# A change to a kernel

A Trainium2 kernel in Tile. Each change is traced through the code before it is run; then its result is given, and at the end why.

## The kernel

This version passes the check below. Parts that the changes do not touch are left out, as marked.

~~~python
from contextlib import ExitStack
import concourse.bass as bass
import concourse.tile as tile
from concourse import mybir
from concourse._compat import with_exitstack
F32 = mybir.dt.float32
I32 = mybir.dt.int32
AF = mybir.ActivationFunctionType
ALU = mybir.AluOpType
AX = mybir.AxisListType
P = 128
NEG = -9000000000000000.0
@with_exitstack
def gat_kernel(
    ctx: ExitStack,
    tc: tile.TileContext,
    xT,
    xn,
    xkvT,
    qT,
    adj,
    wsT,
# ... lines 23 to 33 left out
):
    nc = tc.nc
    B, F, N = xT.shape
    NG, L = adj.shape[3], adj.shape[4]
    H, DH = 16, 32
    C = F // P
    HL = P // DH
    NT = N // P
    BM = B * NG
    S = 2 * NG
    W = H * S
    ND = NG - 1
    WD = H * 2 * ND
    R = P // HL
    HN = (N - NG) // 2
    SCALE = float(1.0 / DH**0.5)
    PSUM = bass.MemoryType.PSUM
    DRAM = bass.MemoryType.DRAM
    const = ctx.enter_context(tc.tile_pool(name="const", bufs=1))
    dram = ctx.enter_context(tc.tile_pool(name="dram", bufs=1, space=DRAM))
    load = ctx.enter_context(tc.tile_pool(name="load", bufs=2))
    sfp = ctx.enter_context(tc.tile_pool(name="sfp", bufs=3))
    msk = ctx.enter_context(tc.tile_pool(name="msk", bufs=2))
    ps_s = ctx.enter_context(tc.tile_pool(name="ps_s", bufs=2, space=PSUM))
    acc = {}
    def bank(name, at=None):
        tag = {} if at is None else {"bufs": 1}
        return acc["pool"].tile([P, 512], F32, tag="acc" if at is None else f"acc{at}", name=name, **tag)
    ctx.enter_context(tc.manual_schedule())
    ws_v = const.tile([P, C, F], F32, name="ws_v")
    ws_s = const.tile([P, 4, 2, F // 2], F32, name="ws_s")
    qw = const.tile([P, C, B], F32, name="qw")
    bo = const.tile([P, C], F32, name="bo")
    wb_sb = const.tile([P, L], F32, name="wb_sb")
    bb_sb = const.tile([P, 1], F32, name="bb_sb")
    kvn = const.tile([P, C, BM], F32, name="kvn")
    g0 = const.tile([P, C, WD], F32, name="g0")
    zero = const.tile([P, HL * 2 * DH], F32, name="zero")
    cq_d = dram.tile([B, H, 2, NG], F32, name="cq_d")
    EARLY = 5
    parts_of = ((0, EARLY), (EARLY, B))
    vw_d = [dram.tile([2, C, (hi - lo) * NG, P], F32, name=f"vw_d{lo}") for lo, hi in parts_of]
    bd_d = [dram.tile([C, hi - lo, 32, HL, 2, DH], F32, name=f"bd_d{lo}") for lo, hi in parts_of]
    g_d = dram.tile([C * C, P, B - 2, WD // C], F32, name="g_d")
    g1_d = dram.tile([C * C, P, WD // C], F32, name="g1_d")
    nz_d = dram.tile([B, N], F32, name="nz_d")
    xs, xns, rss, adjs, nzs, sfs, cqs, gs, vds = {}, {}, {}, {}, {}, {}, {}, {}, {}
    adds, fulls, wts, outs, held, conds, prods = {}, {}, {}, [], [None] * 3, {}, {}
    sums, parts, done, cleared = {}, {}, {}, []
    def behind(one, other):
        if other is not None:
            info = mybir.DependencyInfo(mybir.DependencyClass.Sync, mybir.DependencyReason.DATA)
            tc.add_manual_dep(one.ins, other.ins.name, info, reason="loads in turn")
    def load_x(b, ks=range(C), ins=None):
        if ks[0] == 0:
            xs[b] = load.tile([P, C, N], F32, tag="x", name=f"x{b}", bufs=3)
        at = slice(ks[0], ks[-1] + 1)
        behind(nc.sync.dma_start(xs[b][:, at], xT[b].rearrange("(c p) n -> p c n", p=P)[:, at]), ins)
    def load_xn(b, h, ins=None, js=slice(0, 2)):
        if js.start == 0:
            xns[b, h] = load.tile([P, 2, F], F32, tag="xn", name=f"xn{b}_{h}")
        rows = xn[b].rearrange("(p h j) f -> p h j f", h=2, j=2)[:, h]
        behind(nc.sync.dma_start(xns[b, h][:, js], rows[:, js]), ins)
    def load_adj(b, h, ins=None, ts=slice(0, 2)):
        if ts.start == 0:
            adjs[b, h] = load.tile([P, 2, S * L], I32, tag="adj", name=f"adj{b}_{h}", bufs=3)
        a = adj[b, h * 2 * P : (h + 1) * 2 * P].rearrange("(t p) d m l -> p t (d m l)", p=P)
        behind(nc.sync.dma_start(adjs[b, h][:, ts], a[:, ts]), ins)
    def load_cq(b, ins=None):
        cqs[b] = load.tile([P, HL, S], F32, tag="cq", name=f"cq{b}")
        for a in range(HL):
            behind(nc.sync.dma_start(
                cqs[b][bass.ts(a, R)].rearrange("p h m -> p (h m)"),
                cq_d[b : b + 1, bass.ts(a, HL)].rearrange("b h d m -> b (h d m)").partition_broadcast(R),
            ), ins if a == 0 else None)
    def load_keys(b, ks=range(C), ins=None):
        if ks[0] == 0:
            gs[b] = gp.tile([P, C, WD], F32, tag="g", name=f"g{b}")
        src = g1_d if b == 1 else g_d[:, :, b - 2]
        at = slice(C * ks[0], C * (ks[-1] + 1))
        to = gs[b].rearrange("p c (a w) -> p (c a) w", a=C)[:, at]
        behind(nc.sync.dma_start(to, src.rearrange("x p w -> p x w")[:, at]), ins)
    def load_values(b, ins=None):
        vds[b] = gp.tile([P, HL, 2, DH], F32, tag="vd", name=f"vd{b}", bufs=1)
        for c in range(C):
            behind(nc.sync.dma_start(
                vds[b][bass.ts(c, 32)].rearrange("p e i g -> p (e i g)"), bd_d[b >= EARLY][c, b if b < EARLY else b - EARLY].rearrange("r e i g -> r (e i g)")
            ), ins if c == 0 else None)
    def clear_first():
        n = C * EARLY * 32 // P
        nc.gpsimd.dma_start(
            bd_d[0].rearrange("c b r e i g -> (c b r) (e i g)").rearrange("(n p) w -> p n w", p=P),
            zero.unsqueeze(1).to_broadcast([P, n, HL * 2 * DH]),
        )
    def clear_rest(n, ins):
        rows = (B - EARLY) * 8
        to = bd_d[1][n // 2].rearrange("b r e i g -> (b r) (e i g)").rearrange("(n p) w -> p n w", p=rows)
        behind(nc.sync.dma_start(
            to[:, n % 2 * 2 : n % 2 * 2 + 2], zero[:rows].unsqueeze(1).to_broadcast([rows, 2, HL * 2 * DH])
        ), ins)
    def blocks(n):
        found = []
        bb = bd_d[n].rearrange("c b r e i g -> (c b) r e i g")
        vv = vw_d[n].rearrange("d c (b m) (e g) -> d (c b) m e g", m=NG, e=HL)
        for e in range(HL):
            for i in range(2):
                j = (e * S) // 32 + i
                for d in range(2):
                    lo = max(e * S + d * NG, 32 * j)
                    hi = min(e * S + (d + 1) * NG, 32 * j + 32)
                    if lo < hi:
                        m, r = lo - e * S - d * NG, lo - 32 * j
                        found.append((bb[:, r : r + hi - lo, e, i], vv[d, :, m : m + hi - lo, e]))
        return found
    def clears(b):
        at = cleared.count(b)
        cleared.append(b)
        if b in (1, 2, 3) and (b, at) != (1, 0):
            clear_rest(3 * b - 4 + at, done["exp" if at == 1 else "xsum"])
    def spill(n, queue=nc.sync):
        for _ in range(n):
            queue.dma_start(*copies.pop(0))
    def row_sum(b, j):
        if j == 0:
            rss[b] = msk.tile([P, 4], F32, tag="rs", name=f"rs{b}")
        t = xns[b, j // 2]
        nc.scalar.activation(t[:, j % 2], t[:, j % 2], AF.Identity, accum_out=rss[b][:, j : j + 1])
    def row_mask(b, queue=nc.sync):
        t = msk.tile([P, 4], F32, tag="nz4", name=f"nz4_{b}")
        nc.gpsimd.tensor_scalar(t, rss[b], 0.0, 0.0, ALU.is_equal, ALU.is_equal)
        queue.dma_start(nz_d[b].rearrange("(p j) -> p j", j=4), t)
    def load_nz(b, ins=None):
        nzs[b] = load.tile([P, N], F32, tag="nz", name=f"nz{b}")
        behind(nc.sync.dma_start(nzs[b], nz_d[b : b + 1].partition_broadcast(P)), ins)
    def row_sums(b):
        t = rss[b] = load.tile([P, 2, F], F32, tag="xn", name=f"rx{b}")[:, 0]
        nc.gpsimd.tensor_add(t, xs[b][:, 0], xs[b][:, 1])
        for k in range(2, C):
            nc.gpsimd.tensor_add(t, t, xs[b][:, k])
    def row_flags(b):
        ps = bank(f"ps_nz{b}")
        nc.tensor.matmul(ps[:, :N], ones, rss[b], start=True, stop=True)
        nzs[b] = load.tile([P, N], F32, tag="nz", name=f"nz{b}")
        nc.vector.tensor_scalar(nzs[b], ps[:, :N], 0.0, None, ALU.not_equal)
    def weight_sums():
        (a11, a12), (a21, a22) = [[ws_v[:, 2 * j : 2 * j + 2, bass.ts(i, F // 2)] for j in range(2)] for i in range(2)]
        s1, s2, s3, s4 = (ws_s[:, i] for i in range(4))
        nc.gpsimd.tensor_add(s1, a21, a22)
        nc.gpsimd.tensor_sub(s2, s1, a11)
        nc.gpsimd.tensor_sub(s3, a11, a21)
        nc.gpsimd.tensor_sub(s4, a12, s2)
    def half(l):
        return slice(NG + l * HN, NG + (l + 1) * HN)
    def x_block(b, j, l):
        return xs[b][:, 2 * j : 2 * j + 2, half(l)]
    def x_sum(b, n):
        if b > 0:
            t = xsum.tile([P, 2, HN], F32, tag=f"t{n}", name=f"t{b}_{n}")
        else:
            if n == 1:
                held[0] = sfp.tile([P, C, N], F32, tag="sf", name="t0")
            t = held[0][:, n - 1, : 2 * HN].rearrange("p (k n) -> p k n", k=2)
        sums[b, n] = t
        one, two = {
            1: lambda: (x_block(b, 0, 1), x_block(b, 0, 0)),
            2: lambda: (x_block(b, 1, 1), sums[b, 1]),
            3: lambda: (x_block(b, 1, 1), x_block(b, 0, 1)),
            4: lambda: (x_block(b, 1, 0), sums[b, 2]),
        }[n]()
        done["xsum"] = nc.gpsimd.tensor_sub(t, one, two)
    def product(b, n):
        w, x = {
            1: ((0, 0), lambda: x_block(b, 0, 0)),
            2: ((0, 1), lambda: x_block(b, 1, 0)),
            3: (3, lambda: x_block(b, 1, 1)),
            4: ((1, 1), lambda: sums[b, 4]),
            5: (0, lambda: sums[b, 1]),
            6: (1, lambda: sums[b, 2]),
            7: (2, lambda: sums[b, 3]),
        }[n]
        x = x()
        if n == 1:
            parts[b, "a"] = [bank(f"ps_a{b}_{i}", i if b else None) for i in range(2)]
        if n == 2:
            parts[b, "d"] = bank(f"ps_d{b}", 2 if b else None)
        if n == 5:
            parts[b, "c"] = bank(f"ps_c{b}", 3 if b else None)
        for i in range(2):
            for k in range(2):
                for a in range(HL):
                    at = i * P + a * R
                    if isinstance(w, tuple):
                        lhs = ws_v[:, 2 * w[1] + k, bass.ds(w[0] * F // 2 + at, R)]
                    else:
                        lhs = ws_s[:, w, k, bass.ds(at, R)]
                    if n in (2, 3, 5):
                        to = parts[b, "d" if n == 2 else "c"][bass.ts(a, R), bass.ts(i, HN)]
                        start = k == 0 if n == 2 else (n, i, k) == (5, 0, 0)
                        stop = k == 1 if n == 2 else (n, i, k) == (3, 1, 1)
                    else:
                        to = parts[b, "a"][i][bass.ts(a, R), :HN]
                        start, stop = (n, k) == (1, 0), (n, k) == (4, 1)
                    nc.tensor.matmul(to, lhs, x[:, k], start=start, stop=stop, skip_group_check=n != 2)
    def partial(b, f, l):
        to = block(b, f, l)
        for i in range(2):
            done["partial"] = nc.vector.scalar_tensor_tensor(
                to[:, i], nzs[b][:, half(l)], qw[:, 2 * f + i, b : b + 1], parts[b, "a"][i][:, :HN],
                ALU.mult, ALU.add,
            )
    def block(b, f, l):
        return sfs[b][:, 2 * f : 2 * f + 2, half(l)]
    def joined(b, key, f, l):
        done["joined"] = nc.vector.tensor_add(
            block(b, f, l), parts[b, key][:, : 2 * HN].rearrange("p (i n) -> p i n", i=2), block(b, f, l)
        )
    def new_self(b):
        sfs[b] = sfp.tile([P, C, N], F32, tag="sf", name=f"sf{b}")
        nc.scalar.copy(sfs[b][:, :, :NG], kvn[:, :, bass.ts(b, NG)])
    def mask_mul(b, h):
        a = adjs[b, h].rearrange("p t (m l) -> p (t m) l", l=L)
        p = prods[b, h] = (msk if h == 0 or b == 0 else xsum).tile(
            [P, 2 * S, L + 1], F32, tag="prod", name=f"prod{b}_{h}", bufs=1
        )
        if b == 0:
            nc.scalar.copy(p[:, :, :L], a)
            nc.gpsimd.tensor_mul(p[:, :, :L], p[:, :, :L], wb_sb.unsqueeze(1).to_broadcast([P, 2 * S, L]))
        else:
            for l in range(L):
                nc.scalar.activation(p[:, :, l], a[:, :, l], AF.Identity, scale=wb_sb[:, l : l + 1])
    def mask_count(b, h):
        a = adjs[b, h]
        cond = msk.tile([P, 2 * S], F32, tag="cond", name=f"cond{b}_{h}")
        nc.vector.tensor_reduce(cond, a.rearrange("p t (m l) -> p (t m) l", l=L), AX.X, ALU.add)
        nc.gpsimd.tensor_scalar(prods[b, h][:, :, L], cond, 0.0, NEG, ALU.is_le, ALU.mult)
    def mask_sum(b, h):
        add = conds[b, h] = msk.tile([P, 2 * S], F32, tag="add", name=f"add{b}_{h}")
        done["masks"] = nc.vector.tensor_reduce(add, prods.pop((b, h)), AX.X, ALU.add)
        adds[b, h] = msk.tile([P, 2, HL, S], F32, tag="both", name=f"both{b}_{h}")
    def mask_spread(b, h, quarters=range(4)):
        add = conds[b, h]
        for a in quarters:
            for g in range(HL):
                r = bass.ts(g, R)
                done["spread"] = nc.scalar.copy(adds[b, h][bass.ts(a, R), :, g], add[r].rearrange("p (t m) -> p t m", t=2))
    def full_add(b, nt):
        f = fulls[b, nt] = msk.tile([P, H * S], F32, tag="full", name=f"full{b}_{nt}").rearrange(
            "p (g h m) -> p g h m", g=HL, m=S
        )
        shape = [P, HL, HL, S]
        done["full"] = nc.gpsimd.tensor_add(
            f, cqs[b].unsqueeze(1).to_broadcast(shape),
            adds[b, nt // 2][:, nt % 2].unsqueeze(2).to_broadcast(shape),
        )
    def scores(b, nt, g, bank, ks=range(C), onto=None):
        keys = gs[b].rearrange("p c (a w) -> p c a w", a=HL)
        whole = len(ks) == C and onto is None
# ... lines 291 to 307 left out
    def softmax_view(f):
        return f.rearrange("p (a g) h (d m) -> p a (g h d) m", a=2, m=NG)
    full = [P, 2, H, NG]
    def weigh(b, nt, ps, between=None):
        f = softmax_view(fulls.pop((b, nt)))
        done["mixed"] = nc.vector.tensor_add(
            f[:, :, :, 1:], ps[:, :, : WD // 2].rearrange("p g (h m) -> p g h m", m=ND), f[:, :, :, 1:]
        )
        mx = ps[:, 0, WD // 2 : WD // 2 + 2 * H].rearrange("p (g h) -> p g h", g=2)
        nc.vector.tensor_reduce(mx, f, AX.X, ALU.max)
        if between is not None:
            between()
        s = soft.tile(full, F32, tag="s", name=f"s{b}_{nt}", bufs=3)
        done["weigh"] = nc.vector.tensor_sub(s, f, mx.unsqueeze(3).to_broadcast(full))
        return s
    def expo(s):
        sw = s.rearrange("p a h m -> p (a h m)")
        done["exp"] = nc.scalar.activation(sw, sw, AF.Exp)
    def weigh_half(b, nt, bank, s, a):
        f = bank[:, : H * NG].rearrange("p (h m) -> p h m", m=NG)
        mx = soft.tile([P, H], F32, tag="mxh", name=f"mx{b}_{nt}{a}")
        nc.vector.tensor_reduce(mx, f, AX.X, ALU.max)
        nc.vector.tensor_sub(s[:, a], f, mx.unsqueeze(2).to_broadcast([P, H, NG]))
        nc.scalar.activation(s[:, a], s[:, a], AF.Exp)
    def normal_half(b, nt, s, a, engine):
        sm = soft.tile([P, H], F32, tag="smh", name=f"sm{b}_{nt}{a}")
        nc.vector.tensor_reduce(sm, s[:, a], AX.X, ALU.add)
        nc.vector.reciprocal(sm, sm)
        done["half"] = engine.tensor_mul(s[:, a], s[:, a], sm.unsqueeze(2).to_broadcast([P, H, NG]))
    def turn_half(b, nt, s, a):
        nc.vector.transpose(
            wts[b][:, nt, bass.ts(a, W // 2)], s[:, a].rearrange("p h m -> p (h m)")
        )
    def normal(b, nt, s):
        sm = soft.tile([P, 2, H], F32, tag="sm", name=f"sm{b}_{nt}")
        nc.vector.tensor_reduce(sm, s, AX.X, ALU.add)
        done["sum"] = nc.vector.reciprocal(sm, sm)
        done["normal"] = nc.gpsimd.tensor_mul(s, s, sm.unsqueeze(3).to_broadcast(full))
    def turn(b, nt, s):
        if nt == 0:
            wts[b] = work.tile([P, NT, W], F32, tag="wt", name=f"wt{b}")
        nc.vector.transpose(wts[b][:, nt], s.rearrange("p a h m -> p (a h m)"))
    def attend(b, banks, tiles=slice(0, NT), start=True, stop=True):
        wt = wts[b][:, tiles].rearrange("p t (g w) -> p (t g) w", g=HL)
        vd = vds[b].rearrange("p e i g -> p (e i g)")
        for first, runs in ((True, ((0, 1, 0), (3, 1, 2), (4, 1, 2), (7, 1, 4))), (False, ((1, 2, 1), (5, 2, 3)))):
            for at, n, j in runs:
                for a in range(HL):
                    r = bass.ts(a, R)
                    nc.tensor.matmul(
                        banks[a][bass.ds(at // 2 * DH, n * DH)].rearrange("p (t n) -> p t n", n=32),
                        vd[r, bass.ds(at * DH, n * DH)], wt[r, :, bass.ts(j, 32)],
                        start=start and first, stop=stop and not first,
                    )
    def finish(b, o, banks):
        for c in range(C):
            done["add", c] = nc.vector.tensor_add(o[:, c], banks[c], sfs[b][:, c])
        for c in range(C):
            nc.scalar.activation(o[:, c], o[:, c], AF.Relu, bias=bo[:, c : c + 1])
    def residual(b, c, o):
        nc.gpsimd.tensor_add(o[:, c], o[:, c], xs[b][:, c])
        outs.append((b, c, o))
    def store():
        for b, c, o in outs:
            nc.sync.dma_start(out[b, bass.ts(c, P)], o[:, c])
        outs.clear()
    with tc.tile_pool(name="setup", bufs=1) as sp, tc.tile_pool(name="ps_acc", bufs=4, space=PSUM) as acc["pool"]:
        wq_sb = sp.tile([P, 2, C, F], F32, name="wq_sb")
        wo_sb = sp.tile([P, 2, C, F], F32, name="wo_sb")
        khD = sp.tile([P, 2 * C, B * ND], F32, name="khD")
        kvT = sp.tile([P, C, BM], F32, name="kvT")
        q_sb = sp.tile([P, C, B], F32, name="q_sb")
        sel = sp.tile([P, B], F32, name="sel")
        bs_sb = sp.tile([P, C], F32, name="bs_sb")
        bk_sb = sp.tile([P, 2, C], F32, name="bk_sb")
        bq_sb = sp.tile([P, 2, C], F32, name="bq_sb")
        bo_sb = sp.tile([P, 2, C], F32, name="bo_sb")
        bqw = sp.tile([P, 2, C], F32, name="bqw")
        bqbd = sp.tile([P, 2, C, DH], F32, name="bqbd")
        ones = sp.tile([P, P], F32, name="ones")
        br_sb = sp.tile([P, F], F32, name="br_sb")
        ws_q = load.tile([P, C, F], F32, tag="x", name="ws_q", bufs=3)
        wk_sb = [sfp.tile([P, C, F], F32, tag="sf", name=f"wk{d}") for d in range(2)]
        with tc.tile_pool(name="setup_k", bufs=1) as sk:
            xkv = sk.tile([P, C, BM], F32, name="xkv")
            nzk = sk.tile([P, BM], F32, name="nzk")
            rsk = sk.tile([P, BM], F32, name="rsk")
            nc.vector.memset(ones, 1.0)
            ps_q = ps_s.tile([P, 2, 512], F32, tag="s", name="ps_q4")
# ... lines 397 to 402 left out
                    out=sel, in_=sel, pattern=[[-1, B]], compare_op=ALU.not_equal, fill=1.0,
                    base=-k * DH, channel_multiplier=1,
                )
            warm = bank("ps_warm")
            for _ in range(7):
                nc.tensor.matmul(warm[:, :P], ones, ones, start=True, stop=True)
            def rows(sb, src, queue=nc.sync):
                queue.dma_start(sb, src.rearrange("(c p) f -> p c f", p=P))
            def kv_rows(k, queue=nc.sync):
                rows(xkv[:, k : k + 1], xkvT[bass.ts(k, P)])
                rows(ws_v[:, k : k + 1], wsT[bass.ts(k, P)], queue)
            kv_rows(0, nc.scalar)
            kv_rows(1, nc.scalar)
            nc.scalar.dma_start(bs_sb, b_self)
            nc.scalar.dma_start(bk_sb, bk)
            nc.sync.dma_start(q_sb, qT)
            rows(ws_q, wsT[F:])
            kv_rows(2)
# ... lines 421 to 423 left out
            for d in range(2):
                rows(wq_sb[:, d], wq[d])
            nc.sync.dma_start(br_sb, b_row.partition_broadcast(P))
            load_x(0)
            nc.sync.dma_start(wb_sb, w_bias.partition_broadcast(P))
            load_adj(0, 0)
            nc.sync.dma_start(bq_sb, bq)
            nc.sync.dma_start(bb_sb, b_bias.partition_broadcast(P))
            nc.sync.dma_start(bo_sb, bout)
            for d in range(2):
                rows(wo_sb[:, d], woT[d])
            load_x(1)
            load_adj(0, 1)
            nc.gpsimd.tensor_add(rsk, xkv[:, 0], xkv[:, 1])
            for k in range(2, C):
                nc.gpsimd.tensor_add(rsk, rsk, xkv[:, k])
            kv_ps = [bank(f"ps_kv{fc}") for fc in range(C)]
            def kv_terms(fc, k):
                nc.tensor.matmul(
                    kv_ps[fc][:, :BM], ws_v[:, k, bass.ts(fc, P)], xkv[:, k],
                    start=(k == 0), stop=(k == C - 1),
                )
            for k in range(2):
                for fc in range(C):
                    kv_terms(fc, k)
            for k in range(C):
                nc.tensor.matmul(
                    ps_q[bass.ds(k * DH, B), 0], q_sb[:, k], ws_q[:, k], start=True, stop=True
                )
            q4 = sk.tile([P, F], F32, name="q4")
            nc.scalar.copy(q4, ps_q[:, 0])
            for fc in range(C):
                kv_terms(fc, 2)
            nc.tensor.matmul(ps_q[:, 1, :BM], ones, rsk, start=True, stop=True)
            nc.vector.tensor_scalar(nzk, ps_q[:, 1, :BM], 0.0, None, ALU.not_equal)
            ps = ps_s.tile([P, 2, 512], F32, tag="s", name="ps_q")
            for c in range(C):
                nc.tensor.matmul(
                    ps[:, c % 2, c // 2 * B : (c // 2 + 1) * B], q4[:, bass.ts(c, P)], sel,
                    start=True, stop=True,
                )
            nc.vector.tensor_copy(
                qw.rearrange("p (i a) b -> p a i b", a=2),
                ps[:, :, : 2 * B].rearrange("p a (i b) -> p a i b", b=B),
            )
            for fc in range(C):
                kv_terms(fc, 3)
            for fc in range(C):
                qp = sk.tile([P, B, NG], F32, tag="qp", name=f"qp{fc}", bufs=4)
                engine = nc.gpsimd if fc else nc.vector
                engine.tensor_mul(
                    qp, nzk.rearrange("p (b m) -> p b m", m=NG),
                    qw[:, fc].unsqueeze(2).to_broadcast([P, B, NG]),
                )
                nc.vector.tensor_add(
                    kvn[:, fc], kv_ps[fc][:, :BM], qp.rearrange("p b m -> p (b m)")
                )
                nc.scalar.activation(kvT[:, fc], kvn[:, fc], AF.Identity, bias=bs_sb[:, fc : fc + 1])
            row_sums(0)
            def key_rows(d, jc):
                ps = bank(f"ps_k{d}{jc}")
                for k in range(C):
                    nc.tensor.matmul(
                        ps[:, :BM], wk_sb[d][:, k, bass.ts(jc, P)], kvT[:, k],
                        start=(k == 0), stop=(k == C - 1),
                    )
                p3 = ps[:, :BM].rearrange("p (b m) -> p b m", m=NG)
                kh0 = msk.tile([P, B], F32, tag="kh0", name=f"kh0{d}{jc}", bufs=4)
                nc.scalar.activation(kh0, p3[:, :, 0], AF.Identity, bias=bk_sb[:, d, jc : jc + 1])
                nc.vector.scalar_tensor_tensor(
                    khD[:, d * C + jc].rearrange("p (b m) -> p b m", m=ND), p3[:, :, 1:],
                    bk_sb[:, d, jc : jc + 1], kh0.unsqueeze(2).to_broadcast([P, B, ND]),
                    ALU.add, ALU.subtract,
                )
            def bias_terms(d, c):
                t = msk.tile([P, H * S], F32, tag="full", name=f"bqt{d}{c}")[:, :F]
                nc.vector.scalar_tensor_tensor(
                    t, wq_sb[:, d, c], 1.0, br_sb, ALU.mult, ALU.mult, accum_out=bqw[:, d, c : c + 1],
                )
            def biases():
                nc.vector.tensor_add(bqw, bqw, bq_sb)
                for hl in range(HL):
                    nc.vector.tensor_scalar(
                        bqbd[bass.ts(hl, DH), :, :, hl], bqw[bass.ts(hl, DH)], SCALE, None, ALU.mult
                    )
                nc.vector.tensor_add(bo, bo_sb[:, 0], bo_sb[:, 1])
                nc.vector.tensor_add(bo, bo, bs_sb)
        with tc.tile_pool(name="setup_g", bufs=4) as sg:
            def bias_scores(d):
                ps = bank(f"ps_c{d}")
                for c in range(C):
                    nc.tensor.matmul(
                        ps[bass.ts(c, DH), : B * ND], bqbd[:, d, c], khD[:, d * C + c],
                        start=True, stop=True,
                    )
                t = stages["c"][:, d, :BM]
                nc.scalar.copy(
                    t.rearrange("p (b m) -> p b m", m=NG)[:, :, 1:],
                    ps[:, : B * ND].rearrange("p (b m) -> p b m", m=ND),
                )
                nc.gpsimd.tensor_add(t, t, bb_sb.to_broadcast([P, BM]))
                for c in range(C):
                    nc.gpsimd.dma_start(
                        cq_d[:, bass.ts(c, HL), d].rearrange("b h m -> h b m"),
                        t[c * DH : c * DH + HL].rearrange("p (b m) -> p b m", m=NG),
                    )
            def values(t, ds, k):
                rows = min(P, BM - t * P)
                if k == 0:
                    held[1 + t // 2] = bank(f"ps_v{t}{ds[0]}")
                ps = held[1 + t // 2]
                for i, d in enumerate(ds):
                    nc.tensor.matmul(
                        ps[bass.ds(i * rows, rows)], kvT[:, k, bass.ds(t * P, rows)], wo_sb[:, d, k],
                        start=(k == 0), stop=(k == C - 1),
                    )
                if k == C - 1:
                    v = msk.tile([P, H * S], F32, tag="full", name=f"v{t}{ds[0]}")[:, :F]
                    nc.vector.tensor_copy(v, ps)
                    for i, d in enumerate(ds):
                        edge = EARLY * NG
                        for n, lo, hi in ((0, 0, edge), (1, edge, rows)) if t == 0 else ((1, 0, rows),):
                            nc.gpsimd.dma_start(
                                vw_d[n][d, :, bass.ds(t * P + lo - n * edge, hi - lo)].rearrange("c r w -> r c w"),
                                v[bass.ds(i * rows + lo, hi - lo)].rearrange("p (c w) -> p c w", c=C),
                            )
            stages = {"c": load.tile([P, 2, F], F32, tag="xn", name="c")}
            nc.gpsimd.memset(stages["c"][:, :, :BM], 0.0)
            HB = B // 2
            def keys(runs):
                pairs = [ps_s.tile([P, 2, 512], F32, tag="s", name=f"ps_g{runs[0]}{i}") for i in range(2)]
                at = 0
                for fc, hg, d, lo, hi in runs:
                    n = (hi - lo) * HB * ND
                    for hl in range(HL):
                        r = bass.ts(hl, DH)
                        nc.tensor.matmul(
                            pairs[hl // 2][:, hl % 2, at : at + n], wq_sb[r, d, hg, bass.ts(fc, P)],
                            khD[r, d * C + hg, lo * HB * ND : hi * HB * ND], start=True, stop=True,
                        )
                    at += n
                at = 0
                for fc, hg, d, lo, hi in runs:
                    n = (hi - lo) * HB * ND
                    if (fc, hg) not in stages:
                        stages[fc, hg] = sg.tile([P, B, HL, 2, ND], F32, tag="st", name=f"st{fc}{hg}")
                    st = stages[fc, hg]
                    for half in range(2):
                        to = st[:, lo * HB : hi * HB, bass.ts(half, 2), d].rearrange("p b h m -> p h b m")
                        of = pairs[half][:, :, at : at + n].rearrange("p h (b m) -> p h b m", m=ND)
                        if half == 0:
                            nc.scalar.activation(to, of, AF.Copy, scale=SCALE)
                        else:
                            nc.vector.tensor_scalar(to, of, SCALE, None, ALU.mult)
                    at += n
                    if d == 1 and hi == 2:
                        to, of = g0[:, fc, bass.ts(hg, WD // C)], st[:, 0].rearrange("p h d m -> p (h d m)")
                        nc.gpsimd.tensor_copy(to, of)
                        nc.sync.dma_start(g1_d[C * fc + hg], st[:, 1].rearrange("p h d m -> p (h d m)"))
                        nc.sync.dma_start(g_d[C * fc + hg], st[:, 2:])
            def block_product(n):
                product(0, n)
                f, args = {
                    1: (partial, (0, 0, 0)), 2: (joined, (0, "d", 0, 0)), 6: (partial, (0, 0, 1)),
                    7: (partial, (0, 1, 1)), 5: (joined, (0, "c", 1, 1)), 4: (partial, (0, 1, 0)),
                    3: (joined, (0, "c", 0, 1)),
                }[n]
                f(*args)
            steps = {
                "b": [(biases, ())],
                "c": [(bias_scores, (d,)) for d in range(2)],
                "n": [(row_flags, (b,)) for b in range(2)],
                "p": [(block_product, (n,)) for n in (1, 2, 6, 7, 5, 4, 3)],
                "v": [(values, (t, (d,), k)) for t in range(2) for d in range(2) for k in range(C)],
                "w": [(values, (2, (0, 1), k)) for k in range(C)],
            }
            plan = "bvv vvc vvc vvn vv vvw vv vv w w wn p p p p p p p".split()
            halves = [(fc, hg, d, i) for fc in range(C) for hg in range(C) for d in range(2) for i in range(2)]
            bursts = []
            for n in range(0, len(halves), 3):
                runs = []
                for fc, hg, d, i in halves[n : n + 3]:
                    if runs and runs[-1][:3] == (fc, hg, d):
                        runs[-1] = (fc, hg, d, runs[-1][3], i + 1)
                    else:
                        runs.append((fc, hg, d, i, i + 1))
                bursts.append(runs)
            rest = [(d, hg) for hg in range(C) for d in range(2)]
            first = None
            for n, runs in enumerate(bursts):
                for i in range(len(rest)):
                    if i < (4 if n == 0 else 1) or any(fc == 0 and (d, hg) == rest[0] for fc, hg, d, _, _ in runs):
                        key_rows(*rest.pop(0))
                keys(runs)
                if rest:
                    for d in range(2):
                        bias_terms(d, n)
                    continue
                first = n if first is None else first
                for kind in plan[n - first] if n - first < len(plan) else ():
                    f, args = steps[kind].pop(0)
                    f(*args)
                if n == 7:
                    mask_mul(0, 0)
                if n == 8:
                    mask_count(0, 0)
                if n == 10:
                    mask_sum(0, 0)
                    load_cq(0)
                if n == 4:
                    weight_sums()
                if n == 7:
                    clear_first()
                if n == 9:
                    row_sums(1)
                    copies = blocks(0)
                if n > 9:
                    spill(1, nc.gpsimd)
                if n == 11:
                    new_self(0)
                    for i in range(1, 5):
                        x_sum(0, i)
                if 10 < n < 15:
                    mask_spread(0, 0, (n - 11,))
                if n == 15:
                    mask_mul(0, 1)
                if n == 16:
                    mask_count(0, 1)
                if n == 18:
                    full_add(0, 0)
    acc["pool"] = ctx.enter_context(tc.tile_pool(name="ps_loop", bufs=1, space=PSUM))
    soft = ctx.enter_context(tc.tile_pool(name="soft", bufs=2))
    gp = ctx.enter_context(tc.tile_pool(name="gp", bufs=2))
    work = ctx.enter_context(tc.tile_pool(name="work", bufs=2))
    xsum = ctx.enter_context(tc.tile_pool(name="xsum", bufs=1))
    ident = ctx.enter_context(tc.tile_pool(name="one", bufs=1)).tile([P, P], F32, name="ident")
    with tc.manual_schedule():
        def put_self(banks, lo, hi, q):
            nc.tensor.matmul(
                banks[q][:, : (hi - lo) * P], ident, biased[:, q, lo * P : hi * P], start=True, stop=False
            )
        gs[0] = g0
        prev = None
        o = None
        banks = None
        for b in range(B):
            more = b + 1 < B
            if b == 1:
                nc.gpsimd.memset(ident, 0.0)
# ... lines 673 to 676 left out
            for nt in range(NT):
                last = not more
                final = last and nt == NT - 1
                store()
                if nt == 2 and last:
                    load_values(b)
                if final:
                    ps = [bank(f"ps_s{b}_{nt}{g}", g) for g in range(2)]
                else:
                    pair = ps_s.tile([P, 2, 512], F32, tag="s", name=f"ps_s{b}_{nt}")
                    ps = [pair[:, g] for g in range(2)]
                s = None
                if nt == 0:
                    if b == 0:
                        for g in range(2):
                            scores(b, nt, g, ps[g])
                        mask_sum(b, 1)
                    else:
                        mask_mul(b, 1)
                        product(b, 4)
                        for g in range(2):
# ... lines 698 to 720 left out
                    if last:
                        biased = work.tile([P, C, N], F32, tag="o", name="biased")
# ... lines 723 to 773 left out
                if nt == 2:
# ... lines 775 to 780 left out
                    if b > 0:
                        banks = [bank(f"ps_o{b - 1}_{q}", q) for q in range(4)]
                        attend(b - 1, banks)
                        o = work.tile([P, C, N], F32, tag="o", name=f"o{b - 1}")
# ... lines 785 to 846 left out
                if final:
                    normal(*prev)
                    o_last = gp.tile([P, C, WD], F32, tag="g", name=f"o{b}")[:, :, :N]
                    pair = ps_s.tile([P, 2, 512], F32, tag="s", name=f"ps_o{b}_0")
# ... lines 851 to 856 left out
                    s = soft.tile(full, F32, tag="s", name=f"s{b}_{nt}", bufs=3)
# ... lines 858 to 870 left out
        pair = ps_s.tile([P, 2, 512], F32, tag="s", name=f"ps_o{b}_0_2")
        rest = [pair[:, q] for q in range(2)]
        rest += [bank(f"ps_o{b}_{q}_2", q - 2) for q in (2, 3)]
        for lo, hi, banks in ((0, NT - 1, most), (NT - 1, NT, rest)):
# ... lines 875 to 877 left out
            attend(b, [t[:, : (hi - lo) * P] for t in banks], slice(lo, hi), False)
        def end(lo, hi, banks, q):
            ns = slice(lo * P, hi * P)
            nc.vector.tensor_max(o_last[:, q, ns], banks[q][:, : (hi - lo) * P], xs[b][:, q, ns])
        def send(queue, c, lo, hi):
            queue.dma_start(out_b[:, c : c + 2, lo * P : hi * P], o_last[:, c : c + 2, lo * P : hi * P])
        for q in range(2):
# ... lines 885 to 891 left out
            behind(nc.gpsimd.tensor_add(o_last[:, n, ns], o_last[:, n, ns], xs[b][:, n, ns]), done["half"])
# ... lines 893 to 897 left out
def kernel(**inputs):
# ... lines 899 to 905 left out
    B, N, F = x.shape
    NG = 20
    def chunked(a):
        return np.moveaxis(a.reshape(*a.shape[:-1], F // P, P), -1, 0)
# ... lines 910 to 929 left out
    for name, a in host.items():
        a = np.ascontiguousarray(a)
        arrays[f"in_{name}"] = a
        args.append(nc.dram_tensor(f"in_{name}", a.shape, mybir.dt.from_np(a.dtype), kind="ExternalInput").ap())
    args.append(nc.dram_tensor("out_T", (B, F, N), F32, kind="ExternalOutput").ap())
# ... lines 935 to 939 left out
~~~

## The check

Each version is built for the chip and then run in the instruction-level simulator with its race detector on. The run must end, and the outputs must be finite and agree with the reference within bounds. A version can fail by a data race, a semaphore race, a deadlock, NaN or inf, wrong values, a read of memory that it has not written, or a refusal by the build. The simulator fills memory that was never written with NaN and refuses most reads of bytes that still belong to an earlier tile. Tile gives a tile its slot at its first write; tiles of one tag take their slots in the order in which the code first writes them, while other ready work may be reordered; a deadlock over slots is found when the kernel is built.

## Change 1, to the kernel above

~~~diff
--- before.py
+++ after.py
@@ -549,34 +549,33 @@
                             )
             stages = {"c": load.tile([P, 2, F], F32, tag="xn", name="c")}
             nc.gpsimd.memset(stages["c"][:, :, :BM], 0.0)
-            HB = B // 2
             def keys(runs):
                 pairs = [ps_s.tile([P, 2, 512], F32, tag="s", name=f"ps_g{runs[0]}{i}") for i in range(2)]
                 at = 0
                 for fc, hg, d, lo, hi in runs:
-                    n = (hi - lo) * HB * ND
+                    n = (hi - lo) * ND
                     for hl in range(HL):
                         r = bass.ts(hl, DH)
                         nc.tensor.matmul(
                             pairs[hl // 2][:, hl % 2, at : at + n], wq_sb[r, d, hg, bass.ts(fc, P)],
-                            khD[r, d * C + hg, lo * HB * ND : hi * HB * ND], start=True, stop=True,
+                            khD[r, d * C + hg, lo * ND : hi * ND], start=True, stop=True,
                         )
                     at += n
                 at = 0
                 for fc, hg, d, lo, hi in runs:
-                    n = (hi - lo) * HB * ND
+                    n = (hi - lo) * ND
                     if (fc, hg) not in stages:
                         stages[fc, hg] = sg.tile([P, B, HL, 2, ND], F32, tag="st", name=f"st{fc}{hg}")
                     st = stages[fc, hg]
                     for half in range(2):
-                        to = st[:, lo * HB : hi * HB, bass.ts(half, 2), d].rearrange("p b h m -> p h b m")
+                        to = st[:, lo:hi, bass.ts(half, 2), d].rearrange("p b h m -> p h b m")
                         of = pairs[half][:, :, at : at + n].rearrange("p h (b m) -> p h b m", m=ND)
                         if half == 0:
                             nc.scalar.activation(to, of, AF.Copy, scale=SCALE)
                         else:
                             nc.vector.tensor_scalar(to, of, SCALE, None, ALU.mult)
                     at += n
-                    if d == 1 and hi == 2:
+                    if d == 1 and hi == B:
                         to, of = g0[:, fc, bass.ts(hg, WD // C)], st[:, 0].rearrange("p h d m -> p (h d m)")
                         nc.gpsimd.tensor_copy(to, of)
                         nc.sync.dma_start(g1_d[C * fc + hg], st[:, 1].rearrange("p h d m -> p (h d m)"))
@@ -597,16 +596,17 @@
                 "v": [(values, (t, (d,), k)) for t in range(2) for d in range(2) for k in range(C)],
                 "w": [(values, (2, (0, 1), k)) for k in range(C)],
             }
-            plan = "bvv vvc vvc vvn vv vvw vv vv w w wn p p p p p p p".split()
-            halves = [(fc, hg, d, i) for fc in range(C) for hg in range(C) for d in range(2) for i in range(2)]
+            plan = "bvv vvc vvc vvn vvw vvw vvw vv wn p p p p p p p".split()
+            units = [(fc, hg, d, b) for fc in range(C) for hg in range(C) for d in range(2) for b in range(B)]
             bursts = []
-            for n in range(0, len(halves), 3):
+            while units:
                 runs = []
-                for fc, hg, d, i in halves[n : n + 3]:
+                for fc, hg, d, b in units[: 25 + (len(bursts) % 5 < 3)]:
                     if runs and runs[-1][:3] == (fc, hg, d):
-                        runs[-1] = (fc, hg, d, runs[-1][3], i + 1)
+                        runs[-1] = (*runs[-1][:4], b + 1)
                     else:
-                        runs.append((fc, hg, d, i, i + 1))
+                        runs.append((fc, hg, d, b, b + 1))
+                del units[: 25 + (len(bursts) % 5 < 3)]
                 bursts.append(runs)
             rest = [(d, hg) for hg in range(C) for d in range(2)]
             first = None
@@ -638,18 +638,18 @@
                     row_sums(1)
                     copies = blocks(0)
                 if n > 9:
-                    spill(1, nc.gpsimd)
+                    spill(1 + (n > 17), nc.gpsimd)
                 if n == 11:
                     new_self(0)
                     for i in range(1, 5):
                         x_sum(0, i)
                 if 10 < n < 15:
                     mask_spread(0, 0, (n - 11,))
+                if n == 14:
+                    mask_mul(0, 1)
                 if n == 15:
-                    mask_mul(0, 1)
-                if n == 16:
                     mask_count(0, 1)
-                if n == 18:
+                if n == 17:
                     full_add(0, 0)
     acc["pool"] = ctx.enter_context(tc.tile_pool(name="ps_loop", bufs=1, space=PSUM))
     soft = ctx.enter_context(tc.tile_pool(name="soft", bufs=2))
~~~

### Trace

1. The diff, hunk by hunk.
 - Hunk 1, `keys`: `HB = B // 2` is dropped. `lo`, `hi` now count batches instead of halves. This touches matmul columns in `pairs` (PSUM tag "s"), `khD` slices, `st` slices (tag "st"), and the flush test `hi == B`.
 - Hunk 2: `plan` is rewritten, and `halves` becomes `units`, one per batch, cut into bursts of 26 or 25.
 - Hunk 3: `spill` count becomes `1 + (n > 17)`. `mask_mul(0, 1)` moves from n=15 to 14, `mask_count(0, 1)` from 16 to 15, `full_add(0, 0)` from 18 to 17.

2. Sizes. C = F//128, and `DH`, `H` give F = 512, C = 4. `nz4` with j=4 gives N = 512. NG = 20, ND = 19, S = 40, WD = 608, WD//C = 152. `values(2, (0, 1), k)` packs two blocks of `BM - 256` rows on partitions 0 and `rows`; with B = 16, BM = 320 and rows = 64, the second block starts at partition 64. B = 16 fits every printed shape, so it is used below.

3. Burst sizes. There are 4·4·2·16 = 512 units. The sizes repeat 26, 26, 26, 25, 25 = 128, so there are exactly 20 bursts, n = 0..19. The old code had 64 halves in threes: 22 bursts, n = 0..21. Is the slice consistent with the `del`? `len(bursts)` changes only at `bursts.append(runs)`, after both, so nothing is lost or repeated.

4. Does a burst fit a bank? The widest is 26·19 = 494 columns. `ps_s.tile([P, 2, 512])` gives each `hl % 2` its own 512-column bank, and the Trainium skill's PSUM page limits one matmul output to one bank of 512 fp32. A single run is at most 16·19 = 304 columns. This fits.

5. Runs by hand.
 - Burst 0, units 0..25: (0,0,0,0,16), (0,0,1,0,10). `at` goes 0, 304, 494.
 - Burst 1, units 26..51: (0,0,1,10,16), (0,1,0,0,16), (0,1,1,0,4). `at` goes 0, 114, 418, 494.
 - Burst 2, units 52..77: (0,1,1,4,16), (0,2,0,0,14).
 - Burst 3, units 78..102: (0,2,0,14,16), (0,2,1,0,16), (0,3,0,0,7).
 - Burst 4, units 103..127: (0,3,0,7,16), (0,3,1,0,16).
 The next fc repeats this. Burst 19 ends with (3,3,1,0,16).
 The merge `(*runs[-1][:4], b + 1)` keeps lo and advances hi.

6. Evacuation shapes. `to` is `st[:, lo:hi, ts(half, 2), d]`, seen as [P, 2, hi-lo, 19]; `of` is [P, 2, (b m)] split by 19. Both agree: burst 1, run 3 gives [P, 2, 4, 19] from columns 418..493. `khD[..., lo * ND : hi * ND]` is the right batch range, since khD is laid out "(b m)" with m = ND. Every column read was written by the matmul at the same `at`, as both loops advance by the same n.

7. Is a stage flushed whole? (0,0) with d=1 gets batches 0..9 in burst 0 and 10..15 in burst 1; only the second has `hi == B`. d=0 ended in burst 0. (0,1): burst 1 writes d=0 fully and d=1 0..3, burst 2 writes 4..15 and flushes. A run with hi == 16 occurs once per (fc, hg, d), so `g0`, `g1_d` and `g_d` are each written once from a full tile. At most two or three "st" tiles are newly in use in one burst, and a fifth waits for an earlier tile whose flush is already in the code ahead of it. No cycle.

8. Could the narrower runs create a bank conflict between TensorE row tiles? hl selects row group 32·hl; hl 0..3 go to (pair 0, bank 0), (0,1), (1,0), (1,1). Each row group keeps its own bank across runs, so different row tiles never share one. Within a bank every matmul has `start=True, stop=True`; `first_mm` clears bits, not data, and nothing accumulates.

9. Key rows ahead of use. `rest` has 8 pairs, d fastest. Burst 0 pops four: hg 0 and 1, both d. Burst 1 pops (0,2); burst 2 uses hg 2, d=0. Burst 2 pops (1,2), used in burst 3. Burst 3 uses (0,3): is it there? Its i=0 pop is (0,3), ahead of `keys(runs)`. At i=1 rest[0] is (1,3), absent from burst 3. Burst 4 pops (1,3) before use. `rest[0]` is never indexed when empty. `bias_terms` runs for n = 0..3, all four c, and first = 4 as before.

10. Plan. The new list has 9 + 7 = 16 entries on n = 4..19, exactly the bursts left. Counts: b 1; v 2·8 = 16; c 2; n 2; w 3 + 1 = 4; p 7. They match the lists in `steps`, so no pop from an empty list and no step dropped.

11. Interleaving of v and w. `held[1 + t // 2]` puts t = 0, 1 in held[1] and t = 2 in held[2], so they do not overwrite each other. The w bank opens at n=8, after bank `ps_v10` opened there; `ps_v10` closes at n=9, `ps_v11` opens at n=10 and closes at n=11, and w closes at n=12. At most two of four "acc" banks are open. Then row_flags(1) takes a bank at n=12, evacuated there; p takes two at n=13, one at 14 and one at 17. Every bank they replace has its last reader earlier in the code. No slot cycle.

12. Do the earlier p steps see their inputs? `new_self(0)` and all four `x_sum(0, i)` stand at n=11; product 1 is at n=13, and product 6, the first to use a sum, at n=15. `weight_sums` is at n=4, `nzs[0]` from row_flags(0) at n=7. row_flags(1) at n=12 needs `rss[1]`, written by `row_sums(1)` at n=9. All closed.

13. Spills. Are 12 copies still issued? `blocks(0)`: each e yields 3 pieces (e=0: 0..20, 20..32, 32..40; e=2: 80..96, 96..100, 100..120), 12 in all. Old: n = 10..21, 12. New: n = 10..17 gives 8, n = 18, 19 give 2 each, 12. The list empties exactly. Sources in `vw_d[0]` come from t=0 only (n=5 and 7), and `clear_first` is at n=7, all before n=10.

14. Mask moves. "prod" in `msk` has bufs=1: prod0_0's last read is `mask_sum(0, 0)` at n=10, before n=14. `mask_count(0, 1)` at n=15 finds `prods[0, 1]`. `mask_spread` quarters run at n = 11..14, and in burst 14 the spread precedes mask_mul. `full_add(0, 0)` at n=17 reads all four quarters and `cqs[0]` from n=10. Its "full" slot replaces a v tile whose DMAs are issued by n=12. `mask_sum(b, 1)` stays in the loop, after both.

15. Leftover names: no printed line outside the replaced ones uses `HB` or `halves`. Parts of the main loop, `scores` and `kernel` are left out and cannot be checked. The loop variable b is rebound by `for b in range(B)` before later use.

16. Weighing. No count, slot or ordering breaks. The riskiest new access is the batch-split run ending at column 494 with a stage filled over two bursts; `if d == 1 and hi == B` closes the latter and 26·19 = 494 ≤ 512 the former. The forecast is a pass.

Verdict before the run: it passes the check (chance of passing: 94 in 100).

### Result

The version passed the check.

## Why change 1 passed

A near version deadlocked:

~~~text
DeadlockException: Deadlock detected!
Tile rx1_492 (needed by I-493, InstTensorTensor from kernel.py::170) is waiting for a slot of tag 'xn' of pool 'load' (bufs=2); all of that tag's slots are held by c_238, rx0_230.
Tile ps_g121_675 (needed by I-680, InstMatmult from kernel.py::571) is waiting for a slot of tag 's' of pool 'ps_s' (bufs=2); all of that tag's slots are held by ps_g031_620, ps_g120_674.
If the tiles on a line above must be live at the same time, raise bufs= for their tag or give some of them another tag.
  line 929, in kernel: with tile.TileContext(nc) as tc:
~~~

From that version to this one (the hunks that bear on the fault; 10 others are left out):

~~~diff
--- before.py
+++ after.py
@@ -556,38 +550,35 @@
             stages = {"c": load.tile([P, 2, F], F32, tag="xn", name="c")}
             nc.gpsimd.memset(stages["c"][:, :, :BM], 0.0)
-            HB = B // 2
-            def keys(fc, hg):
-                n = HB * ND
-                pairs = [ps_s.tile([P, 2, 512], F32, tag="s", name=f"ps_g{fc}{hg}{i}") for i in range(2)]
-                more = [bank(f"ps_h{fc}{hg}{i}", i) for i in range(2)]
-                for i in range(3):
+            def keys(runs):
+                pairs = [ps_s.tile([P, 2, 512], F32, tag="s", name=f"ps_g{runs[0]}{i}") for i in range(2)]
+                at = 0
+                for fc, hg, d, lo, hi in runs:
+                    n = (hi - lo) * ND
                     for hl in range(HL):
                         r = bass.ts(hl, DH)
-                        d, lo, hi, at = ((0, 0, 2, 0), (1, 0, 1, 2), (1, 1, 2, 0))[(i - hl % 2) % 3]
-                        if lo == 1:
-                            to = more[hl // 2][:, bass.ts(hl % 2, n)]
-                        else:
-                            to = pairs[hl // 2][:, hl % 2, at * n : (at + hi - lo) * n]
                         nc.tensor.matmul(
-                            to, wq_sb[r, d, hg, bass.ts(fc, P)], khD[r, d * C + hg, lo * n : hi * n],
-                            start=True, stop=True,
+                            pairs[hl // 2][:, hl % 2, at : at + n], wq_sb[r, d, hg, bass.ts(fc, P)],
+                            khD[r, d * C + hg, lo * ND : hi * ND], start=True, stop=True,
                         )
-                st = sg.tile([P, B, HL, 2, ND], F32, tag="st", name=f"st{fc}{hg}")
-                for d, lo, hi in ((0, 0, 2), (1, 0, 1), (1, 1, 2)):
+                    at += n
+                at = 0
+                for fc, hg, d, lo, hi in runs:
+                    n = (hi - lo) * ND
+                    if (fc, hg) not in stages:
+                        stages[fc, hg] = sg.tile([P, B, HL, 2, ND], F32, tag="st", name=f"st{fc}{hg}")
+                    st = stages[fc, hg]
                     for half in range(2):
-                        to = st[:, lo * HB : hi * HB, bass.ts(half, 2), d].rearrange("p b h m -> p h b m")
-                        if lo == 1:
-                            of = more[half][:, : 2 * n].rearrange("p (h b m) -> p h b m", h=2, m=ND)
-                        else:
-                            of = pairs[half][:, :, 2 * d * n : 2 * d * n + (hi - lo) * n]
-                            of = of.rearrange("p h (b m) -> p h b m", m=ND)
+                        to = st[:, lo:hi, bass.ts(half, 2), d].rearrange("p b h m -> p h b m")
+                        of = pairs[half][:, :, at : at + n].rearrange("p h (b m) -> p h b m", m=ND)
                         if half == 0:
                             nc.scalar.activation(to, of, AF.Copy, scale=SCALE)
                         else:
                             nc.vector.tensor_scalar(to, of, SCALE, None, ALU.mult)
-                to, of = g0[:, fc, bass.ts(hg, WD // C)], st[:, 0].rearrange("p h d m -> p (h d m)")
-                nc.gpsimd.tensor_copy(to, of)
-                nc.sync.dma_start(g1_d[C * fc + hg], st[:, 1].rearrange("p h d m -> p (h d m)"))
-                nc.sync.dma_start(g_d[C * fc + hg], st[:, 2:])
+                    at += n
+                    if d == 1 and hi == B:
+                        to, of = g0[:, fc, bass.ts(hg, WD // C)], st[:, 0].rearrange("p h d m -> p (h d m)")
+                        nc.gpsimd.tensor_copy(to, of)
+                        nc.sync.dma_start(g1_d[C * fc + hg], st[:, 1].rearrange("p h d m -> p (h d m)"))
+                        nc.sync.dma_start(g_d[C * fc + hg], st[:, 2:])
             def block_product(n):
                 product(0, n)
@@ -608,41 +597,58 @@
                 "w": [(values, (2, (0, 1), k)) for k in range(C)],
             }
-            plan = "mk mk mk mk mmvvv mmvvv bvvv bvvv vvc vvc wwn ww pp pn pp pp".split()
-            bursts = [(fc, hg) for hs in ((0, 1), (2, 3)) for fc in range(C) for hg in hs]
-            def gap(kinds):
-                for kind in kinds:
+            plan = "bvv vvc vvc vvn vvw vvw vvw vv wn p p p p p p p".split()
+            units = [(fc, hg, d, b) for fc in range(C) for hg in range(C) for d in range(2) for b in range(B)]
+            bursts = []
+            while units:
+                runs = []
+                for fc, hg, d, b in units[: 25 + (len(bursts) % 5 < 3)]:
+                    if runs and runs[-1][:3] == (fc, hg, d):
+                        runs[-1] = (*runs[-1][:4], b + 1)
+                    else:
+                        runs.append((fc, hg, d, b, b + 1))
+                del units[: 25 + (len(bursts) % 5 < 3)]
+                bursts.append(runs)
+            rest = [(d, hg) for hg in range(C) for d in range(2)]
+            first = None
+            for n, runs in enumerate(bursts):
+                for i in range(len(rest)):
+                    if i < (4 if n == 0 else 1) or any(fc == 0 and (d, hg) == rest[0] for fc, hg, d, _, _ in runs):
+                        key_rows(*rest.pop(0))
+                keys(runs)
+                if rest:
+                    for d in range(2):
+                        bias_terms(d, n)
+                    continue
+                first = n if first is None else first
+                for kind in plan[n - first] if n - first < len(plan) else ():
                     f, args = steps[kind].pop(0)
                     f(*args)
-            gap("kkkk")
-            for n, (fc, hg) in enumerate(bursts):
-                keys(fc, hg)
-                gap(plan[n])
-                if n == 3:
+                if n == 7:
+                    mask_mul(0, 0)
+                if n == 8:
+                    mask_count(0, 0)
+                if n == 10:
+                    mask_sum(0, 0)
+                    load_cq(0)
+                if n == 4:
                     weight_sums()
-                if n == 5:
+                if n == 7:
+                    clear_first()
+                if n == 9:
                     row_sums(1)
-                if n == 6:
-                    mask_mul(0, 0)
-                    clear_first()
-                if n == 7:
-                    mask_count(0, 0)
-                if n == 8:
                     copies = blocks(0)
-                    mask_sum(0, 0)
-                if 8 < n < 15:
-                    spill(2, nc.gpsimd)
-                if n == 9:
+                if n > 9:
+                    spill(1 + (n > 17), nc.gpsimd)
+                if n == 11:
                     new_self(0)
                     for i in range(1, 5):
                         x_sum(0, i)
-                if 8 < n < 13:
-                    mask_spread(0, 0, (n - 9,))
-                if n == 11:
-                    load_cq(0)
-                if n == 12:
+                if 10 < n < 15:
+                    mask_spread(0, 0, (n - 11,))
+                if n == 14:
                     mask_mul(0, 1)
-                if n == 13:
+                if n == 15:
                     mask_count(0, 1)
-                if n == 14:
+                if n == 17:
                     full_add(0, 0)
     acc["pool"] = ctx.enter_context(tc.tile_pool(name="ps_loop", bufs=1, space=PSUM))
~~~

It holds because the third "xn" tile is first written after both earlier ones have their last readers in the code. That tag has two slots in pool "load", taken by rx0 and c. `row_sums(1)` stands at n = 9. The plan begins "bvv vvc vvc vvn" at n = 4, so both `bias_scores` calls run at n = 5 and 6 and `row_flags(0)` at n = 7.

In the near version `row_sums(1)` stood at n = 5, while "vvc vvc wwn" put `bias_scores` at n = 8 and 9 and `row_flags(0)` at n = 10. The message names it: rx1 waits, c and rx0 hold. With order kept inside the manual schedule, Pool stops at rx1. c's own readers, `nc.gpsimd.tensor_add(t, t, bb_sb...)` and the Pool DMAs, come behind it. Pool also owes `mask_mul(0, 0)` its multiply, so Vector likely stops in `mask_sum(0, 0)` at n = 8 and never evacuates ps_g031 (n = 9). Scalar frees its half, ps_g120 takes that slot, and ps_g121 waits. TensorE is then inside `keys` at n = 10, ahead of the `row_flags(0)` that would free rx0. The cycle closes. The slot rule comes from the statement of the check and the message.

On a chip. No chip run of this version is shown, and a pass in the simulator leaves that open.

The trace in hindsight. The forecast was right. Steps 10 to 12 carry it: the plan counts, and `row_flags(0)` at n = 7 with `rss[1]` from `row_sums(1)` at n = 9. They check counts, data and the "acc" banks, but the two "xn" slots and c's release at n = 6 are not examined, so the riskiest spot is only half closed.

Step 7 gives a loose bound, though not a wrong one, in "At most two or three "st" tiles are newly in use in one burst": a stage has 32 units and a burst at most 26, so a burst opens at most one and touches at most two.

Step 2's B = 16 is a fit, with the host shapes left out; step 15 rests on left-out lines. The pass shows that no left-out line breaks this run and settles the open slot question; it does not itself show B.

To carry over. When work is re-planned across bursts in a manual schedule, list for each shared tag the burst of every tile's first write and of the last reader of the tile it replaces. A first write placed ahead of that reader on the same in-order engine can close a cycle through the other engines.
